# A change to a kernel

A Trainium2 kernel in Tile for eight cores. Each change is traced through the code before it is run; then its result is given, and at the end why.

## The reference

~~~python
import numpy as np
import jax
import jax.numpy as jnp
def _softmax(x, axis=-1):
    return jax.nn.softmax(x, axis=axis)
def _gelu(x):
    return jax.nn.gelu(x, approximate=True)
def _silu(x):
    return jax.nn.silu(x)
def _sigmoid(x):
    return jax.nn.sigmoid(x)
def _layernorm(x, axis=-1, eps=1e-05):
    m = jnp.mean(x, axis=axis, keepdims=True)
    v = jnp.var(x, axis=axis, keepdims=True)
    return (x - m) / jnp.sqrt(v + eps)
def _scatter_add(tgt, idx, src, axis=0):
    return tgt.at[idx].add(src)
def _segment_sum(src, seg, n):
    return jax.ops.segment_sum(src, seg, n)
kernel_name = 'mk_xattn_seq_d1_seqx_r2_59d396'
def setup_float32(seed: int=0):
    np.random.seed(seed)
    _w = jnp.asarray
    def _rec_inputs():
        import jax
        import jax.numpy as jnp
        _rk = jax.random.key(0)
        x = -0.0001548 + 1 * jax.random.normal(jax.random.fold_in(_rk, 1), (16, 100, 640), jnp.float32)
        _lenS = 100 - jax.random.randint(jax.random.fold_in(_rk, 7), (16,), 0, max(1, 100 // 4) + 1, jnp.int32)
        _lenS2 = 722 - jax.random.randint(jax.random.fold_in(_rk, 8), (16,), 0, max(1, 722 // 4) + 1, jnp.int32)
        _ctx_768P = jax.random.normal(jax.random.fold_in(_rk, 11), (16, 16, 384), jnp.float32)
        _ctx_768c = jax.random.dirichlet(jax.random.fold_in(_rk, 511), 0.3 * jnp.ones((16,), jnp.float32), (16, 722))
        _ctx_768t = jnp.einsum('bsk,bkd->bsd', _ctx_768c, _ctx_768P)
        _ctx_768t = _ctx_768t * jax.lax.rsqrt(jnp.mean(jnp.square(_ctx_768t)) + 1e-12) * 0.953939
        ctx_768 = 0.00141353 + 0.998943 * (_ctx_768t + 0.3 * jax.random.normal(jax.random.fold_in(_rk, 611), (16, 722, 384), jnp.float32))
        return (x, ctx_768)
    x, ctx_768 = _rec_inputs()
    def _L0_xattn_setup():
        import jax, jax.numpy as jnp
        import numpy as np
        HEADS = 8
        NUM_TOKENS = 4
        CROSS_ATTENTION_DIM = 384
        def _mha(q, k, v, heads=HEADS):
            B, Sq, H = q.shape
            Sk = k.shape[1]
            d = H // heads
            qh = q.reshape(B, Sq, heads, d).transpose(0, 2, 1, 3)
            kh = k.reshape(B, Sk, heads, d).transpose(0, 2, 1, 3)
            vh = v.reshape(B, Sk, heads, d).transpose(0, 2, 1, 3)
            scores = jnp.einsum('bhqd,bhkd->bhqk', qh, kh) * jnp.asarray(d, q.dtype) ** (-0.5)
            probs = jax.nn.softmax(scores, axis=-1)
            out = jnp.einsum('bhqk,bhkd->bhqd', probs, vh)
            return out.transpose(0, 2, 1, 3).reshape(B, Sq, H)
        key = jax.random.key(0)
        ks = jax.random.split(key, 10)
        B, S, H, CAD, T = (4, 512, 640, CROSS_ATTENTION_DIM, NUM_TOKENS)
        sc = 0.02
        return {'hidden_states': jax.random.normal(ks[0], (B, S, H), jnp.float32), 'encoder_hidden_states': jax.random.normal(ks[1], (B, 77 + T, CAD), jnp.float32), 'Wq': jax.random.normal(ks[2], (H, H), jnp.float32) * sc, 'Wk': jax.random.normal(ks[3], (CAD, H), jnp.float32) * sc, 'Wv': jax.random.normal(ks[4], (CAD, H), jnp.float32) * sc, 'Wq_ca': jax.random.normal(ks[5], (T, H), jnp.float32) * sc, 'Wk_ca': jax.random.normal(ks[6], (CAD, H), jnp.float32) * sc, 'Wv_ca': jax.random.normal(ks[7], (CAD, H), jnp.float32) * sc, 'Wout': jax.random.normal(ks[8], (H, H), jnp.float32) * sc, 'b_out': jnp.zeros((H,), jnp.float32)}
    _L0_xattn_all = _L0_xattn_setup()
    _L0_xattn_in = {k: v for k, v in _L0_xattn_all.items() if k in ('Wq', 'Wk', 'Wv', 'Wq_ca', 'Wk_ca', 'Wv_ca', 'Wout', 'b_out')}
    del _L0_xattn_all
    return {'x': x, 'ctx_768': ctx_768, 'L0_xattn_Wq': _L0_xattn_in['Wq'], 'L0_xattn_Wk': _L0_xattn_in['Wk'], 'L0_xattn_Wv': _L0_xattn_in['Wv'], 'L0_xattn_Wq_ca': _L0_xattn_in['Wq_ca'], 'L0_xattn_Wk_ca': _L0_xattn_in['Wk_ca'], 'L0_xattn_Wv_ca': _L0_xattn_in['Wv_ca'], 'L0_xattn_Wout': _L0_xattn_in['Wout'], 'L0_xattn_b_out': _L0_xattn_in['b_out']}
def reference_float32(x, ctx_768, L0_xattn_Wq, L0_xattn_Wk, L0_xattn_Wv, L0_xattn_Wq_ca, L0_xattn_Wk_ca, L0_xattn_Wv_ca, L0_xattn_Wout, L0_xattn_b_out):
    import jax
    import jax.numpy as jnp
    def _L0_xattn_ref(hidden_states, encoder_hidden_states, Wq, Wk, Wv, Wq_ca, Wk_ca, Wv_ca, Wout, b_out):
        import jax, jax.numpy as jnp
        import numpy as np
        HEADS = 8
        NUM_TOKENS = 4
        CROSS_ATTENTION_DIM = 384
        def _mha(q, k, v, heads=HEADS):
            B, Sq, H = q.shape
            Sk = k.shape[1]
            d = H // heads
            qh = q.reshape(B, Sq, heads, d).transpose(0, 2, 1, 3)
            kh = k.reshape(B, Sk, heads, d).transpose(0, 2, 1, 3)
            vh = v.reshape(B, Sk, heads, d).transpose(0, 2, 1, 3)
            scores = jnp.einsum('bhqd,bhkd->bhqk', qh, kh) * jnp.asarray(d, q.dtype) ** (-0.5)
            probs = jax.nn.softmax(scores, axis=-1)
            out = jnp.einsum('bhqk,bhkd->bhqd', probs, vh)
            return out.transpose(0, 2, 1, 3).reshape(B, Sq, H)
        residual = hidden_states
        unet_size = residual.shape[1]
        end_pos = encoder_hidden_states.shape[1] - NUM_TOKENS
        enc = encoder_hidden_states[:, :end_pos, :]
        ca = encoder_hidden_states[:, end_pos:, :]
        query = hidden_states @ Wq
        keyt = enc @ Wk
        valt = enc @ Wv
        hs = _mha(query, keyt, valt)
        ca_q1 = jnp.einsum('btc,th->bch', ca, Wq_ca)
        indices = np.linspace(0, CROSS_ATTENTION_DIM - 1, unet_size).astype(np.int64)
        ca_q1 = ca_q1[:, indices, :]
        ca_hs1 = _mha(ca_q1, residual, residual)
        ca_q2 = ca_hs1 @ Wq
        ca_k2 = ca @ Wk_ca
        ca_v2 = ca @ Wv_ca
        ca_hs2 = _mha(ca_q2, ca_k2, ca_v2)
        out = hs + ca_hs2
        out = out @ Wout + b_out
        out = out + residual
        return out
    x = _L0_xattn_ref(x, ctx_768, L0_xattn_Wq, L0_xattn_Wk, L0_xattn_Wv, L0_xattn_Wq_ca, L0_xattn_Wk_ca, L0_xattn_Wv_ca, L0_xattn_Wout, L0_xattn_b_out)
    return x
_drawn_inputs = setup_float32
def setup_float32(seed=0):
    import zlib
    import numpy as np
    out = dict(_drawn_inputs(seed))
    spreads = {'L0_xattn_b_out': (0.0, 0.1)}
    factors = {'L0_xattn_Wq': 8.0, 'L0_xattn_Wk': 8.0, 'L0_xattn_Wq_ca': 8.0, 'L0_xattn_Wk_ca': 8.0}
    for name, (base, spread) in spreads.items():
        noise = np.random.default_rng([zlib.crc32(name.encode()), seed]).standard_normal(out[name].shape)
        drawn = base * np.exp(spread * noise) if base else spread * noise
        out[name] = jnp.asarray(drawn.astype(out[name].dtype))
    for name, factor in factors.items():
        out[name] = (out[name] * factor).astype(out[name].dtype)
    return out
def setup_inputs():
    return {k: jnp.asarray(v).astype(jnp.bfloat16) for k, v in setup_float32(0).items()}
def reference(**inputs):
    out = reference_float32(**{k: v.astype(jnp.float32) for k, v in inputs.items()})
    return jax.tree.map(lambda v: v.astype(jnp.bfloat16), out)
~~~

## The kernel

This version passes the check below.

~~~python
import numpy as np
import ml_dtypes
import concourse.bass as bass
from concourse import mybir
from concourse.bass_isa import ReduceOp
from concourse.libnrt import get_dma_mask_from_physical, logical_to_physical_core_id
from concourse.libnrt import PhysicalAddress
F32 = mybir.dt.float32
BF16 = mybir.dt.bfloat16
ACT = mybir.ActivationFunctionType
ALU = mybir.AluOpType
AX = mybir.AxisListType
ENG = mybir.EngineType
B = 2
S = 100
H = 640
C = 384
NH = 8
D = 80
NK = 718
NT = 4
KT = 6
KOFF = [0, 128, 256, 384, 512, 590]
SCALE = float(D) ** -0.5
PIECES = []
for _j in range(5):
    for _h in range(NH):
        lo, hi = max(128 * _j, D * _h), min(128 * _j + 128, D * _h + D)
        if lo < hi:
            PIECES.append((_j, _h))
NP = len(PIECES)
def input_shard_spec():
    chip = ("core_a", "core_b", "hbm")
    return {"x": (chip, None, None), "ctx_768": (chip, None, None)}
def _masks():
    p = np.arange(128)
    mq = np.zeros((128, NP), np.float32)
    for i, (j, h) in enumerate(PIECES):
        mq[(128 * j + p) // D == h, i] = SCALE
    mh = np.zeros((128, 5, NH), np.float32)
    for j in range(5):
        for h in range(NH):
            mh[(128 * j + p) // D == h, j, h] = 1.0
    b, r, h, t = p // 64, (p // 32) % 2, (p // 4) % 8, p % 4
    mr = np.zeros((128, B, NH), np.float32)
    mv = np.zeros((128, NH), np.float32)
    for hh in range(NH):
        for bb in range(B):
            mr[(b == bb) & (r == 0) & (h == hh), bb, hh] = SCALE
        mv[h == hh, hh] = 1.0
    tail = (p >= 50).astype(np.float32).reshape(128, 1)
    return np.concatenate(
        [mq, mh.reshape(128, -1), mr.reshape(128, -1), mv, tail], axis=1
    ).astype(np.float32)
def _sel():
    idx = np.linspace(0, C - 1, S).astype(np.int64)
    s = np.zeros((C, S), np.float32)
    s[idx, np.arange(S)] = 1.0
    return s.reshape(3, 128, S).transpose(1, 0, 2).reshape(128, 3 * S)
def kernel(tc, ins, outs):
    nc = tc.nc
    x, ctx = ins["x"], ins["ctx_768"]
    out = outs[0]
    cst16 = np.concatenate([np.eye(128, dtype=np.float32), _sel()], axis=1)
    cst16_d = nc.inline_tensor(cst16.astype(ml_dtypes.bfloat16), name="cst16")
    cst32_d = nc.inline_tensor(_masks(), name="cst32")
    NM = NP + 40 + 16 + 8 + 1
    with (
        tc.tile_pool(name="w", bufs=1) as wp,
        tc.tile_pool(name="wk", bufs=2) as kp,
        tc.psum_pool(name="ps", bufs=2) as pp,
    ):
        def persist(shape, dtype, name):
            return wp.tile(shape, dtype, name=name)
        ctxn = [persist([128, KT, C], BF16, f"ctxn{b}") for b in range(B)]
        cst = persist([128, 128 + 3 * S], BF16, "cst")
        msk = persist([128, NM], F32, "msk")
        wk = persist([128, 3, H], BF16, "wk")
        wv = persist([128, 3, H], BF16, "wv")
        wq = persist([128, 5, H], BF16, "wq")
        wo = persist([128, 5, H], BF16, "wo")
        wkca = persist([128, 3, H], BF16, "wkca")
        wvca = persist([128, 3, H], BF16, "wvca")
        wqca = persist([128, H], BF16, "wqca")
        xna = persist([S, B, H], BF16, "xna")
        xn = [xna[:, b, :] for b in range(B)]
        carep = persist([128, C], BF16, "carep")
        xa = [persist([S, NH, D + 1], BF16, f"xa{b}") for b in range(B)]
        bias = persist([S, H], BF16, "bias")
        ident = cst[:, 0:128]
        def sel(c):
            return cst[:, 128 + c * S : 128 + (c + 1) * S]
        o = 0
        mq = msk[:, o : o + NP]
        o += NP
        mh = msk[:, o : o + 40].rearrange("p (j h) -> p j h", j=5)
        o += 40
        mr = msk[:, o : o + 16].rearrange("p (b h) -> p b h", b=B)
        o += 16
        mv = msk[:, o : o + 8]
        o += 8
        mtail = msk[:, o : o + 1]
        def load_ctx(b, eng):
            eng.dma_start(
                out=ctxn[b][:, 0:5, :],
                in_=ctx[b, 0:640, :].rearrange("(t p) c -> p t c", p=128),
            )
            eng.dma_start(out=ctxn[b][0:82, 5, :], in_=ctx[b, 640:722, :])
        def load_w(t, name, eng):
            eng.dma_start(out=t[:], in_=ins[name][:, :].rearrange("(k p) n -> p k n", p=128))
        junk = persist([128, 512], BF16, "junk")
        nc.vector.memset(junk[:], 0.0)
        nc.vector.memset(wqca[:], 0.0)
        nc.scalar.dma_start(out=cst[:, 0:128], in_=cst16_d[:, 0:128])
        load_ctx(0, nc.sync)
        load_w(wk, "L0_xattn_Wk", nc.sync)
        nc.scalar.dma_start(out=xna[:], in_=x[:, :, :].rearrange("b s h -> s b h"))
        nc.scalar.dma_start(out=msk[:], in_=cst32_d[:, :])
        load_w(wq, "L0_xattn_Wq", nc.sync)
        for b in range(B):
            nc.scalar.dma_start(
                out=carep[b * 64 : b * 64 + 64, :],
                in_=ctx[b, NK : NK + NT, :].unsqueeze(0).to_broadcast([16, NT, C]),
            )
        nc.scalar.dma_start(out=wqca[0:NT, :], in_=ins["L0_xattn_Wq_ca"][:, :])
        nc.sync.dma_start(
            out=bias[:], in_=ins["L0_xattn_b_out"][:].unsqueeze(0).to_broadcast([S, H])
        )
        nc.sync.dma_start(out=cst[:, 128:], in_=cst16_d[:, 128:])
        load_w(wv, "L0_xattn_Wv", nc.sync)
        load_ctx(1, nc.sync)
        load_w(wkca, "L0_xattn_Wk_ca", nc.sync)
        load_w(wvca, "L0_xattn_Wv_ca", nc.sync)
        load_w(wo, "L0_xattn_Wout", nc.sync)
        ctxT = [persist([128, 3, NK + NT], BF16, f"ctxT{b}") for b in range(B)]
        kT = [persist([128, 5, NK], BF16, f"kT{b}") for b in range(B)]
        vv = [persist([128, KT, NH, D + 1], BF16, f"vv{b}") for b in range(B)]
        xT = persist([128, 5, B * S], BF16, "xT")
        qm = persist([128, NP, B, S], BF16, "qm")
        pT = [
            [persist([128, KT, 128], BF16, f"pT{b}_{h}") for h in range(NH)]
            for b in range(B)
        ]
        p1T = [persist([S, NH, 128], BF16, f"p1T{b}") for b in range(B)]
        xb = [persist([S, H], F32, f"xb{b}") for b in range(B)]
        p2c = [persist([S, 128], BF16, f"p2c{b}") for b in range(B)]
        p2T = [persist([128, S], BF16, f"p2T{b}") for b in range(B)]
        recv = [persist([S, 7, H], BF16, f"recv{b}") for b in range(B)]
        res = [persist([S, H], BF16, f"res{b}") for b in range(B)]
        for b in range(B):
            for h in range(NH):
                nc.vector.memset(pT[b][h][:, :, S:128], 0.0)
            nc.gpsimd.memset(p1T[b][:, :, S:128], 0.0)
            nc.gpsimd.memset(p2c[b][:], 0.0)
            nc.gpsimd.memset(vv[b][:, 0:5, :, D : D + 1], 1.0)
            nc.gpsimd.memset(xa[b][:, :, D : D + 1], 1.0)
        nc.gpsimd.memset(recv[0][:].rearrange("p b c -> p (b c)").bitcast(F32), 0.0)
        nc.vector.memset(recv[1][:].rearrange("p b c -> p (b c)").bitcast(F32), 0.0)
        for b in range(B):
            nc.gpsimd.tensor_copy(
                vv[b][:, 5, :, D : D + 1], mtail.unsqueeze(1).to_broadcast([128, NH, 1])
            )
            nc.gpsimd.tensor_copy(
                xa[b][:, :, 0:D], xn[b].rearrange("p (h d) -> p h d", h=NH)
            )
        def g_tile(dtype=F32):
            return pp.tile(
                [128, 512 if dtype == F32 else 1024], dtype, name="g", tag="g", bufs=4
            )
        def s_tile():
            return pp.tile([128, 2, 512], F32, name="s", tag="s", bufs=2)
        def copy(eng, o_, i_):
            if eng is nc.scalar:
                nc.scalar.copy(o_, i_)
            else:
                nc.vector.tensor_copy(o_, i_)
        mm = nc.tensor.matmul
        def st_ctxT(b, c, eng):
            ps = g_tile(BF16)
            for t in range(KT):
                n = 128 if t < 5 else 82
                nc.tensor.transpose(
                    ps[:, t * 128 : t * 128 + n],
                    ctxn[b][0:n, t, c * 128 : c * 128 + 128],
                    ident[0:n, 0:n],
                )
            copy(eng, ctxT[b][:, c, :], ps[:, 0 : NK + NT])
        def st_k(b, j, *engs):
            for half in range(2):
                ps = g_tile()
                for c in range(3):
                    mm(
                        ps[:, 0:359],
                        wk[:, c, j * 128 : j * 128 + 128],
                        ctxT[b][:, c, half * 359 : half * 359 + 359],
                        start=(c == 0),
                        stop=(c == 2),
                    )
                copy(engs[half], kT[b][:, j, half * 359 : half * 359 + 359], ps[:, 0:359])
        def st_v(b, t, *engs):
            for half in range(2):
                ps = g_tile()
                eng = engs[half]
                for c in range(3):
                    mm(
                        ps[:, 0:320],
                        ctxT[b][:, c, KOFF[t] : KOFF[t] + 128],
                        wv[:, c, half * 320 : half * 320 + 320],
                        start=(c == 0),
                        stop=(c == 2),
                    )
                o_ = vv[b][:, t, half * 4 : half * 4 + 4, 0:D]
                i_ = ps[:, 0:320].rearrange("p (h d) -> p h d", h=4)
                if t < 5:
                    copy(eng, o_, i_)
                elif eng is nc.scalar:
                    nc.scalar.activation(o_, i_, ACT.Copy, scale=mtail)
                else:
                    nc.vector.tensor_scalar(o_, i_, mtail, None, ALU.mult)
        def st_xT():
            ps = g_tile(BF16)
            for b in range(B):
                for k in range(5):
                    nc.tensor.transpose(
                        ps[:, k * 200 + b * S : k * 200 + b * S + S],
                        xn[b][:, k * 128 : k * 128 + 128],
                        ident[0:S, 0:S],
                    )
            copy(nc.vector, xT[:].rearrange("p k n -> p (k n)"), ps[:, 0:1000])
        def st_q(j):
            ps = g_tile()
            for k in range(5):
                mm(
                    ps[:, 0:200],
                    wq[:, k, j * 128 : j * 128 + 128],
                    xT[:, k, :],
                    start=(k == 0),
                    stop=(k == 4),
                )
            idx = [i for i, (jj, _) in enumerate(PIECES) if jj == j]
            p0, n = idx[0], len(idx)
            nc.vector.tensor_tensor(
                qm[:, p0 : p0 + n, :, :].rearrange("p n b q -> p n (b q)"),
                ps[:, 0:200].unsqueeze(1).to_broadcast([128, n, 200]),
                mq[:, p0 : p0 + n].unsqueeze(2).to_broadcast([128, n, 200]),
                ALU.mult,
            )
        pend = {}
        def st_s(b, h):
            ps = s_tile()
            pcs = [(i, j) for i, (j, hh) in enumerate(PIECES) if hh == h]
            for t in range(KT):
                for n, (i, j) in enumerate(pcs):
                    mm(
                        ps[:, t // 3, (t % 3) * S : (t % 3) * S + S],
                        kT[b][:, j, KOFF[t] : KOFF[t] + 128],
                        qm[:, i, b, :],
                        start=(n == 0),
                        stop=(n == len(pcs) - 1),
                    )
            mx = kp.tile([128, S], F32, name="mx", bufs=3)
            nc.vector.tensor_reduce(
                mx[:],
                ps[:, :, 0:300].rearrange("p a (t q) -> p q a t", t=3),
                AX.XY,
                ALU.max,
            )
            gx = kp.tile([128, S], F32, name="gx", bufs=3)
            nc.gpsimd.partition_all_reduce(gx[:], mx[:], 128, ReduceOp.max)
            pend[(b, h)] = (ps, gx)
        def st_e(b, h):
            ps, gx = pend.pop((b, h))
            sd = kp.tile([128, KT, S], F32, name="sd", bufs=3)
            nc.vector.tensor_tensor(
                sd[:].rearrange("p (a t) q -> p a t q", a=2),
                ps[:, :, 0:300].rearrange("p a (t q) -> p a t q", t=3),
                gx[:].unsqueeze(1).unsqueeze(1).to_broadcast([128, 2, 3, S]),
                ALU.subtract,
            )
            nc.scalar.activation(pT[b][h][:, :, 0:S], sd[:], ACT.Exp)
        hs = [None] * B
        hsT = [None] * B
        def st_pv(b, heads):
            ps = g_tile()
            if heads[0] == 0:
                hs[b] = kp.tile([S, H], BF16, name="hs")
            for i, h in enumerate(heads):
                for t in range(KT):
                    mm(
                        ps[:, i * 81 : i * 81 + 81],
                        pT[b][h][:, t, :],
                        vv[b][:, t, h, :],
                        start=(t == 0),
                        stop=(t == KT - 1),
                    )
            norm(ps, hs[b][:, heads[0] * D : (heads[-1] + 1) * D], len(heads))
        def norm(ps, dst, n):
            o4 = ps[0:S, 0 : n * 81].rearrange("p (h d) -> p h d", h=n)
            ri = kp.tile([S, n, 1], F32, name=f"ri{n}")
            nc.vector.reciprocal(ri[:], o4[:, :, D : D + 1])
            nc.vector.tensor_tensor(
                dst.rearrange("p (h d) -> p h d", h=n),
                o4[:, :, 0:D],
                ri[:].to_broadcast([S, n, D]),
                ALU.mult,
            )
        def st_hsT(b, js, eng):
            ps = g_tile()
            if js[0] == 0:
                hsT[b] = kp.tile([128, 5, S], BF16, name="hsT")
            n = len(js)
            for i, j in enumerate(js):
                mm(
                    ps[:, i * S : i * S + S],
                    hs[b][:, j * 128 : j * 128 + 128],
                    ident[0:S, 0:S],
                    start=True,
                    stop=False,
                )
                mm(
                    ps[:, i * S : i * S + S],
                    v2bd[:, j * 128 : j * 128 + 128],
                    p2T[b][:],
                    start=False,
                    stop=True,
                )
            copy(
                eng,
                hsT[b][:, js[0] : js[0] + n, :].rearrange("p j q -> p (j q)"),
                ps[:, 0 : n * S],
            )
        wps = {}
        def st_wo(b, half, js):
            if js[0] == 0:
                wps[(b, half)] = g_tile()
            ps2 = wps[(b, half)]
            hf = slice(half * 320, half * 320 + 320)
            for j in js:
                mm(
                    ps2[0:S, 0:320],
                    hsT[b][:, j, :],
                    wo[:, j, hf],
                    start=(j == 0),
                    stop=(j == 4),
                )
            if js[-1] == 4:
                nc.vector.tensor_tensor(
                    res[b][:, hf], ps2[0:S, 0:320], xb[b][:, hf], ALU.add
                )
        caT = persist([128, 3, 128], BF16, "caT")
        wbd = persist([128, 5, 4, NH, NT], BF16, "wbd")
        caG = [persist([128, NH, S], BF16, f"caG{b}") for b in range(B)]
        zz_l = persist([128, S], BF16, "zz_l")
        p1 = [None] * B
        hh1 = [None] * B
        k2bd = [persist([128, 5, NH, NT], BF16, f"k2bd{b}") for b in range(B)]
        v2bd = persist([128, H], BF16, "v2bd")
        hs1T = persist([128, 5, B * S], BF16, "hs1T")
        q2T = persist([128, 5, B * S], BF16, "q2T")
        def ca_T():
            psx = g_tile(BF16)
            for c in range(3):
                nc.tensor.transpose(
                    psx[:, c * 128 : c * 128 + 128], carep[:, c * 128 : c * 128 + 128], ident
                )
            copy(nc.scalar, caT[:].rearrange("p c n -> p (c n)"), psx[:, 0:384])
        def ca_w():
            ps = g_tile()
            for j in range(5):
                mm(
                    ps[:, j * NT : j * NT + NT],
                    wqca[:, j * 128 : j * 128 + 128],
                    ident[:, 0:NT],
                    start=True,
                    stop=True,
                )
            for r in range(4):
                nc.vector.tensor_tensor(
                    wbd[:, :, r, :, :],
                    ps[:, 0:20].rearrange("p (j t) -> p j t", j=5).unsqueeze(2).to_broadcast([128, 5, NH, NT]),
                    mh.unsqueeze(3).to_broadcast([128, 5, NH, NT]),
                    ALU.mult,
                )
        def ca_g():
            ps = g_tile()
            for c in range(3):
                mm(ps[:, 0:S], caT[:, c, :], sel(c), start=(c == 0), stop=(c == 2))
            copy(nc.scalar, zz_l[:], ps[:, 0:S])
        def ca_z():
            ps = g_tile()
            for j in range(5):
                mm(
                    ps[:, 0:200],
                    wbd[:, j, :, :, :].rearrange("p r h t -> p (r h t)"),
                    xT[:, j, :],
                    start=(j == 0),
                    stop=(j == 4),
                )
            for b in range(B):
                nc.vector.tensor_tensor(
                    caG[b][:],
                    ps[:, b * S : b * S + S].unsqueeze(1).to_broadcast([128, NH, S]),
                    mr[:, b, :].unsqueeze(2).to_broadcast([128, NH, S]),
                    ALU.mult,
                )
        def st_xb():
            for b in range(B):
                nc.vector.tensor_tensor(xb[b][:], xn[b], bias[:], ALU.add)
        def warm(n):
            ps = g_tile()
            for _ in range(n):
                mm(ps[:], junk[:, 0:128], junk[:], start=True, stop=True)
        def ca_kv():
            ps = g_tile()
            for j in range(5):
                for c in range(3):
                    mm(
                        ps[:, j * 8 : j * 8 + 8],
                        wkca[:, c, j * 128 : j * 128 + 128],
                        caT[:, c, :].rearrange("p (b g t) -> p b g t", b=B, g=16)[:, :, 0, :],
                        start=(c == 0),
                        stop=(c == 2),
                    )
            for b in range(B):
                nc.vector.tensor_tensor(
                    k2bd[b][:],
                    ps[:, 0:40].rearrange("p (j b t) -> p j b t", j=5, b=B)[:, :, b, :].unsqueeze(2).to_broadcast([128, 5, NH, NT]),
                    mh.unsqueeze(3).to_broadcast([128, 5, NH, NT]),
                    ALU.mult,
                )
            for half in range(2):
                ps = g_tile()
                for c in range(3):
                    mm(
                        ps[:, 0:320],
                        caT[:, c, :],
                        wvca[:, c, half * 320 : half * 320 + 320],
                        start=(c == 0),
                        stop=(c == 2),
                    )
                nc.vector.tensor_tensor(
                    v2bd[:, half * 320 : half * 320 + 320].rearrange("p (h d) -> p h d", h=4),
                    ps[:, 0:320].rearrange("p (h d) -> p h d", h=4),
                    mv[:, half * 4 : half * 4 + 4].unsqueeze(2).to_broadcast([128, 4, D]),
                    ALU.mult,
                )
        def ca_s1(b):
            p1[b] = kp.tile([S, NH, S], BF16, name="p1")
            for half in range(2):
                ps = g_tile()
                mm(
                    ps[0:S, 0:400],
                    zz_l[:],
                    caG[b][:, half * 4 : half * 4 + 4, :].rearrange("p h q -> p (h q)"),
                    start=True,
                    stop=True,
                )
                v = ps[0:S, 0:400].rearrange("p (h k) -> p h k", h=4)
                m1 = kp.tile([S, 4], F32, name="m1")
                nc.vector.tensor_reduce(m1[:], v, AX.X, ALU.max)
                d1 = kp.tile([S, 4, S], F32, name="d1")
                nc.vector.tensor_tensor(
                    d1[:], v, m1[:].unsqueeze(2).to_broadcast([S, 4, S]), ALU.subtract
                )
                nc.scalar.activation(p1[b][:, half * 4 : half * 4 + 4, :], d1[:], ACT.Exp)
        def ca_p1T(b):
            ps = g_tile(BF16)
            for h in range(NH):
                nc.tensor.transpose(ps[0:S, h * S : h * S + S], p1[b][:, h, :], ident[0:S, 0:S])
            copy(
                nc.scalar,
                p1T[b][:, :, 0:S],
                ps[0:S, 0:800].rearrange("p (h q) -> p h q", h=NH),
            )
        def ca_hs1(b):
            hh1[b] = kp.tile([S, H], BF16, name="h1")
            for half in range(2):
                ps = g_tile()
                for hh in range(4):
                    h = half * 4 + hh
                    mm(
                        ps[:, hh * 81 : hh * 81 + 81],
                        p1T[b][:, h, :],
                        xa[b][:, h, :],
                        start=True,
                        stop=True,
                    )
                norm(ps, hh1[b][:, half * 320 : half * 320 + 320], 4)
        def ca_hs1T(b):
            h1 = hh1[b]
            ps2 = g_tile(BF16)
            for k in range(5):
                nc.tensor.transpose(
                    ps2[:, k * S : k * S + S], h1[:, k * 128 : k * 128 + 128], ident[0:S, 0:S]
                )
            copy(
                nc.scalar,
                hs1T[:, :, b * S : b * S + S],
                ps2[:, 0:500].rearrange("p (k q) -> p k q", k=5),
            )
        def ca_q2(j):
            ps = g_tile()
            for k in range(5):
                mm(
                    ps[:, 0:200],
                    wq[:, k, j * 128 : j * 128 + 128],
                    hs1T[:, k, :],
                    start=(k == 0),
                    stop=(k == 4),
                )
            nc.scalar.mul(q2T[:, j, :], ps[:, 0:200], SCALE)
        def ca_s2():
            ps = g_tile()
            for b in range(B):
                for j in range(5):
                    mm(
                        ps[0:S, b * 32 : b * 32 + 32],
                        q2T[:, j, b * S : b * S + S],
                        k2bd[b][:, j, :, :].rearrange("p h t -> p (h t)"),
                        start=(j == 0),
                        stop=(j == 4),
                    )
            v = ps[0:S, 0:64].rearrange("p (g t) -> p g t", t=NT)
            m2 = kp.tile([S, 16], F32, name="m2")
            nc.vector.tensor_reduce(m2[:], v, AX.X, ALU.max)
            e2 = kp.tile([S, 16, NT], F32, name="e2")
            nc.vector.tensor_tensor(
                e2[:], v, m2[:].unsqueeze(2).to_broadcast([S, 16, NT]), ALU.subtract
            )
            nc.scalar.activation(e2[:], e2[:], ACT.Exp)
            l2 = kp.tile([S, 16], F32, name="l2")
            nc.vector.tensor_reduce(l2[:], e2[:], AX.X, ALU.add)
            r2 = kp.tile([S, 16], F32, name="r2")
            nc.vector.reciprocal(r2[:], l2[:])
            for b in range(B):
                nc.vector.tensor_tensor(
                    p2c[b][:, b * 64 : b * 64 + 32].rearrange("p (g t) -> p g t", t=NT),
                    e2[:, b * 8 : b * 8 + 8, :],
                    r2[:, b * 8 : b * 8 + 8].unsqueeze(2).to_broadcast([S, 8, NT]),
                    ALU.mult,
                )
        def ca_p2T():
            ps2 = g_tile(BF16)
            for b in range(B):
                nc.tensor.transpose(ps2[:, b * S : b * S + S], p2c[b][:], ident[0:S, 0:S])
            for b in range(B):
                copy(nc.scalar, p2T[b][:], ps2[:, b * S : b * S + S])
        groups = [list(range(8))]
        def send(cc, b):
            sem = cc.sems[b]
            for arm in tc.SwitchCoreId([ENG.Pool], n=512):
                rank = arm.logical % 8
                base = arm.logical - rank
                def phys(r):
                    return logical_to_physical_core_id(base + r, arm.node_id_4)
                root = PhysicalAddress.from_phys(phys(0), node_id=arm.node_id_4)
                if rank != 0:
                    cc.remote_dma(
                        recv[b][:, rank - 1, :],
                        res[b][:],
                        remote_sem=sem,
                        pid=root.pnc,
                        routing_id=arm.pa.rid,
                        dma_engine_mask=get_dma_mask_from_physical(arm.pa.phys, phys(0)),
                    )
                else:
                    total = sum(
                        get_dma_mask_from_physical(phys(r), phys(0)).bit_count()
                        for r in range(1, 8)
                    )
                    cc.wait_entry_barrier(synchronizes=[recv[0][:], recv[1][:]])
                    cc.wait_inc(sem, total, acquire=[recv[b][:]])
            nc.sync.dma_start(
                out=out[2:16, :, :].rearrange("(r b) q n -> b q r n", b=B)[b],
                in_=recv[b][:],
            )
        V, A = nc.vector, nc.scalar
        with tc.collective(replica_groups=groups, shared_outs=[recv[0][:], recv[1][:]], sems=2) as cc:
            with tc.manual_schedule(engines={ENG.PE, ENG.DVE, ENG.Activation, ENG.Pool}):
                warm(16)
                st_ctxT(0, 0, A)
                st_ctxT(0, 1, V)
                st_ctxT(0, 2, A)
                st_k(0, 0, A, V)
                st_xT()
                st_k(0, 1, A, V)
                st_k(0, 2, A, V)
                st_q(0)
                st_q(1)
                ca_T()
                ca_w()
                st_s(0, 0)
                st_q(2)
                st_xb()
                st_k(0, 3, A, A)
                ca_g()
                st_e(0, 0)
                st_s(0, 1)
                st_q(3)
                st_v(0, 0, A, A)
                st_e(0, 1)
                st_s(0, 2)
                st_k(0, 4, A, A)
                st_q(4)
                st_e(0, 2)
                st_s(0, 3)
                st_v(0, 1, A, A)
                st_v(0, 2, A, V)
                st_e(0, 3)
                st_s(0, 4)
                st_v(0, 3, A, A)
                st_ctxT(1, 0, V)
                st_e(0, 4)
                st_s(0, 5)
                st_ctxT(1, 1, A)
                st_ctxT(1, 2, V)
                st_v(0, 4, A, A)
                st_e(0, 5)
                st_s(0, 6)
                st_k(1, 0, A, A)
                st_v(0, 5, A, V)
                st_e(0, 6)
                st_s(0, 7)
                st_k(1, 1, A, A)
                ca_z()
                st_e(0, 7)
                st_s(1, 0)
                st_k(1, 2, A, A)
                ca_s1(0)
                st_e(1, 0)
                st_s(1, 1)
                st_k(1, 3, A, A)
                ca_s1(1)
                st_e(1, 1)
                st_s(1, 2)
                ca_p1T(0)
                st_k(1, 4, A, A)
                st_e(1, 2)
                st_s(1, 3)
                ca_hs1(0)
                ca_p1T(1)
                st_pv(0, (0, 1, 2, 3, 4))
                st_e(1, 3)
                st_s(1, 4)
                ca_hs1T(0)
                ca_hs1(1)
                st_pv(0, (5, 6, 7))
                st_e(1, 4)
                st_s(1, 5)
                st_v(1, 0, A, A)
                ca_hs1T(1)
                ca_kv()
                st_e(1, 5)
                st_s(1, 6)
                ca_q2(0)
                ca_q2(1)
                st_v(1, 1, A, A)
                ca_q2(2)
                ca_q2(3)
                st_e(1, 6)
                st_s(1, 7)
                ca_q2(4)
                st_v(1, 2, A, A)
                ca_s2()
                st_v(1, 3, A, A)
                st_e(1, 7)
                ca_p2T()
                st_v(1, 4, A, V)
                st_hsT(0, (0, 1, 2), A)
                st_hsT(0, (3, 4), A)
                st_v(1, 5, A, V)
                st_wo(0, 0, range(5))
                st_wo(0, 1, range(5))
                st_pv(1, (0, 1, 2, 3, 4))
                st_pv(1, (5, 6, 7))
                st_hsT(1, (0, 1, 2), A)
                st_wo(1, 0, (0, 1, 2))
                st_wo(1, 1, (0, 1, 2))
                st_hsT(1, (3, 4), A)
                st_wo(1, 0, (3, 4))
                st_wo(1, 1, (3, 4))
            for b in range(B):
                nc.scalar.dma_start(out=out[b, :, :], in_=res[b][:])
            send(cc, 0)
            send(cc, 1)
~~~

## The check

Each version is built for the chip and then run in the instruction-level simulator with its race detector on. The run must end, and the outputs must be finite and agree with the reference within bounds. A version can fail by a data race, a semaphore race, a deadlock, NaN or inf, wrong values, a read of memory that it has not written, or a refusal by the build. The simulator fills memory that was never written with NaN and refuses most reads of bytes that still belong to an earlier tile. Tile gives a tile its slot at its first write; tiles of one tag take their slots in the order in which the code first writes them, while other ready work may be reordered; a deadlock over slots is found when the kernel is built.

## Change 1, to the kernel above

~~~diff
--- before.py
+++ after.py
@@ -457,12 +457,14 @@
                 )
                 v = ps[0:S, 0:400].rearrange("p (h k) -> p h k", h=4)
                 m1 = kp.tile([S, 4], F32, name="m1")
-                nc.vector.tensor_reduce(m1[:], v, AX.X, ALU.max)
-                d1 = kp.tile([S, 4, S], F32, name="d1")
-                nc.vector.tensor_tensor(
-                    d1[:], v, m1[:].unsqueeze(2).to_broadcast([S, 4, S]), ALU.subtract
-                )
-                nc.scalar.activation(p1[b][:, half * 4 : half * 4 + 4, :], d1[:], ACT.Exp)
+                nc.vector.tensor_reduce(m1[:], v, AX.X, ALU.max, negate=True)
+                for hh in range(4):
+                    nc.scalar.activation(
+                        p1[b][:, half * 4 + hh, :],
+                        v[:, hh, :],
+                        ACT.Exp,
+                        bias=m1[:, hh : hh + 1],
+                    )
         def ca_p1T(b):
             ps = g_tile(BF16)
             for h in range(NH):
@@ -591,7 +593,6 @@
                 ca_w()
                 st_s(0, 0)
                 st_q(2)
-                st_xb()
                 st_k(0, 3, A, A)
                 ca_g()
                 st_e(0, 0)
@@ -605,71 +606,72 @@
                 st_e(0, 2)
                 st_s(0, 3)
                 st_v(0, 1, A, A)
-                st_v(0, 2, A, V)
+                st_v(0, 2, A, A)
                 st_e(0, 3)
                 st_s(0, 4)
                 st_v(0, 3, A, A)
                 st_ctxT(1, 0, V)
                 st_e(0, 4)
                 st_s(0, 5)
-                st_ctxT(1, 1, A)
+                ca_z()
+                st_v(0, 4, A, A)
+                st_ctxT(1, 1, V)
                 st_ctxT(1, 2, V)
-                st_v(0, 4, A, A)
                 st_e(0, 5)
                 st_s(0, 6)
                 st_k(1, 0, A, A)
                 st_v(0, 5, A, V)
                 st_e(0, 6)
                 st_s(0, 7)
+                ca_s1(0)
                 st_k(1, 1, A, A)
-                ca_z()
                 st_e(0, 7)
                 st_s(1, 0)
                 st_k(1, 2, A, A)
-                ca_s1(0)
+                ca_p1T(0)
                 st_e(1, 0)
                 st_s(1, 1)
+                ca_s1(1)
                 st_k(1, 3, A, A)
-                ca_s1(1)
                 st_e(1, 1)
                 st_s(1, 2)
-                ca_p1T(0)
+                ca_hs1(0)
                 st_k(1, 4, A, A)
+                st_xb()
                 st_e(1, 2)
                 st_s(1, 3)
-                ca_hs1(0)
                 ca_p1T(1)
                 st_pv(0, (0, 1, 2, 3, 4))
+                ca_hs1T(0)
                 st_e(1, 3)
                 st_s(1, 4)
-                ca_hs1T(0)
                 ca_hs1(1)
                 st_pv(0, (5, 6, 7))
+                st_v(1, 0, A, A)
                 st_e(1, 4)
                 st_s(1, 5)
-                st_v(1, 0, A, A)
                 ca_hs1T(1)
+                st_v(1, 1, A, A)
                 ca_kv()
                 st_e(1, 5)
                 st_s(1, 6)
                 ca_q2(0)
                 ca_q2(1)
-                st_v(1, 1, A, A)
                 ca_q2(2)
                 ca_q2(3)
+                ca_q2(4)
                 st_e(1, 6)
                 st_s(1, 7)
-                ca_q2(4)
+                ca_s2()
                 st_v(1, 2, A, A)
-                ca_s2()
-                st_v(1, 3, A, A)
                 st_e(1, 7)
                 ca_p2T()
+                st_v(1, 3, A, A)
+                st_hsT(0, (0, 1, 2), V)
+                st_hsT(0, (3, 4), A)
                 st_v(1, 4, A, V)
-                st_hsT(0, (0, 1, 2), A)
-                st_hsT(0, (3, 4), A)
+                st_wo(0, 0, range(5))
                 st_v(1, 5, A, V)
-                st_wo(0, 0, range(5))
                 st_wo(0, 1, range(5))
                 st_pv(1, (0, 1, 2, 3, 4))
                 st_pv(1, (5, 6, 7))
@@ -679,7 +681,5 @@
                 st_hsT(1, (3, 4), A)
                 st_wo(1, 0, (3, 4))
                 st_wo(1, 1, (3, 4))
-            for b in range(B):
-                nc.scalar.dma_start(out=out[b, :, :], in_=res[b][:])
             send(cc, 0)
             send(cc, 1)
~~~

### Trace

1. The diff, hunk by hunk.
 - `ca_s1`: `tensor_reduce` into `m1` gains `negate=True`. Tag `d1`, its subtract and the single `[S, 4, S]` Exp go. Four ScalarE Exps read PSUM `v[:, hh, :]`, with bias `m1[:, hh : hh + 1]`, and write `p1[b][:, half * 4 + hh, :]`.
 - `st_xb()` leaves its early place.
 - The schedule list is reordered: `ca_z`, `ca_s1`, `ca_p1T`, `ca_hs1`, `ca_hs1T`, `ca_q2(4)`, `ca_s2`, several `st_v`, `st_ctxT(1, 1)`, `st_hsT(0, ...)` and `st_wo(0, 0)` move. Some copy engines switch between A and V. `st_xb()` reappears after `st_k(1, 4)`.
 - The tail: the loop `nc.scalar.dma_start(out=out[b, :, :], in_=res[b][:])` is removed. Nothing takes its place in the hunk.

2. `ca_s1` arithmetic. For b=0, half=0, `ps[0:S, 0:400]` holds four heads of 100 columns. `m1` is [100, 4] F32 and now holds minus the maximum. The Trainium skill (ScalarE: Activation LUTs) gives ACTIVATE as func(scale * in + bias), so with the default scale this is exp(v - max), the same value as before. The four writes go to heads 0, 1, 2, 3; for half=1 they go to 4, 5, 6, 7. Every column of `p1[b]` (8 × 100) is written before `ca_p1T` transposes it.

3. Are the new operands legal? ScalarE may read F32 from PSUM. The output is bf16 in SBUF, so the 4-byte write rule of PSUM does not apply. The bias is an SBUF [100, 1] pointer starting on partition 0, as the input does. Is there a bank conflict between the VectorE reduce and the ScalarE reads of one bank? ScalarE needs `m1`, which the reduce writes, so the reduce has completed before the first Exp starts. The matmul precedes both by data. The slot's next writer waits for the release of the tile, which depends on all its accessors, the four Exps included. No overlap remains.

4. Softmax normalisation after `d1` goes: `norm` divides by the column that comes from `xa[b][:, :, D : D + 1]` = 1.0. It does not depend on `d1`. No other line names `d1`.

5. Does the new order read something before its writer?
 - `ca_z()` follows `st_s(0, 5)`. It reads `wbd` (from `ca_w`, before `st_s(0, 0)`), `xT` (from `st_xT`) and `mr` (a load). Its outputs `caG[0]` and `caG[1]` precede `ca_s1(0)`, after `st_s(0, 7)`, and `ca_s1(1)`, after `st_s(1, 1)`. `zz_l` comes from `ca_g`, early.
 - `ca_p1T(0)` comes after `ca_s1(0)`; `ca_hs1(0)` after that; `ca_hs1T(0)` later. For b=1: `ca_s1(1)`, `ca_p1T(1)`, `ca_hs1(1)`, `ca_hs1T(1)` stand in that order.
 - `ca_q2(0)` to `ca_q2(4)` follow `ca_hs1T(1)`; `ca_s2` follows `ca_q2(4)` and `ca_kv`; `ca_p2T` follows `ca_s2`; `st_hsT(0, ...)` follows `ca_p2T`, and `v2bd` is written in `ca_kv`.
 - `st_xb` is before `st_wo(0, 0)`, the first reader of `xb`.
 Each read still stands behind its writer.

6. Main chain. `st_ctxT(1, 0)`, `(1, 1)`, `(1, 2)` all precede `st_k(1, 0)`. Head 1 covers 80 to 159, thus j=0 and 1, and `st_k(1, 1)` is before `st_s(1, 1)`. Head 4 covers 320 to 399, j=2 and 3, and `st_k(1, 3)` is before `st_s(1, 2)`. Head 6 covers 480 to 559, j=3 and 4, with `st_k(1, 4)` before `st_s(1, 3)`. `st_v(0, 0..5)` all precede `st_pv(0, ...)`; `st_v(1, 0..5)` are all listed before `st_pv(1, ...)`. No call is lost: `st_v(1, 3)`, `(1, 4)` and `(1, 5)` are still there.

7. Slots. Can tag `g` (4 slots, one bank each) jam under the manual order? Most stages write one tile and read it in the same stage. Only `wps` spans stages: `st_wo(1, 0)` and `st_wo(1, 1)` hold two while `st_hsT(1, (3, 4))` takes a third. That is 3 of 4. `st_wo(0, 0)` now finishes with `range(5)` before `st_v(1, 5)` begins, so nothing is held there. Tag `s` has 2 slots, and each `st_e` stands between the surrounding `st_s` pairs, so at most two are pending: after `st_s(0, 1)`, `st_e(0, 0)` was already listed. `p1` has 2 slots and two tiles in all; `h1` and `hs` likewise. No cycle over slots appears.

8. Moved engine arguments. `st_hsT(0, (0, 1, 2), V)` passes `nc.vector`, and `copy` then uses `tensor_copy` from PSUM F32 to SBUF bf16, a legal form. `st_v(0, 2, A, A)` has t=2 < 5, so `copy` takes the scalar branch. `st_ctxT(1, 1, V)` copies a BF16 PSUM tile by VectorE, and reads of any dtype are allowed.

9. The removed tail. Who writes `out[0:2]` now? The remaining stores are in `send`: `out=out[2:16, :, :].rearrange("(r b) q n -> b q r n", b=B)[b]`. With b=0, r=0..6 the rows are 2, 4, ..., 14; with b=1 they are 3, 5, ..., 15. Together these are 2 to 15, never 0 or 1.

10. Could `recv` carry rank 0's rows? It is `[S, 7, H]`, and the sends land in `recv[b][:, rank - 1, :]` for ranks 1 to 7, that is slots 0 to 6. The branch for rank 0 is only the barrier and `wait_inc`, with no store of `res`. So on rank 0 `res[0]` and `res[1]` are computed and read by nobody. The removed loop was the only writer of rows 0 and 1, and no hunk alters `send`.

11. Consequence: batches 0 and 1 of the 16 stay as they were allocated on every core. The check fills never-written memory with NaN, so 2 × 100 × 640 elements of the output are NaN when it is compared. No instruction reads those rows, so no refused read comes before it; the run itself ends, since the semaphores of `send` do not depend on the removed stores.

12. Weighing. The riskiest new access in the computation, ScalarE on the `g` bank after the VectorE reduce, is closed by the dependence on `m1`. The missing stores are certain on every schedule and show as NaN in the final output. The forecast is NaN in rows 0 and 1, ahead of plain wrong values, since the rows hold fill and not finite data.

Verdict before the run: it produces NaN or inf (chance of passing: 3 in 100).

### Result

The version gave wrong values.

~~~text
AssertionError: relative error 3.520896e-01 > 2e-2
assert 0.3520896014498916 < 0.02
~~~

## Trying a fix

Steps 9 and 10 found it: rows 0 and 1 of `out` have no writer. Two of 16 batches, likely left at zero rather than NaN, give about sqrt(2/16) = 0.354, near the reported 0.3520896 against 0.02. A repair must store `res[0]` and `res[1]` there.

~~~diff
--- before.py
+++ after.py
@@ -682,4 +682,6 @@
                 st_wo(1, 0, (3, 4))
                 st_wo(1, 1, (3, 4))
+            for b in range(B):
+                nc.scalar.dma_start(out=out[b, :, :], in_=res[b][:])
             send(cc, 0)
             send(cc, 1)
~~~

The two stores fill rows 0 and 1 from `res`, and the stores in `send` fill 2 to 15, so all 16 batches have a writer. The stores only read `res`, as the sends do, and take no new slot. The remaining risk is a small error in the new Exp form that the large one hid, but 0.352 lies so close to the share of two empty batches that little room is left for it. Chance of passing: 95 in 100.

The patched version passed the check.

The run confirms that the two restored stores are enough; the patched version was not run on a chip. It cures the fault and adds no order beyond what those stores need. It gives up one part of the change, the removal of the loop. The result does not print what rows 0 and 1 held, and the reordering and the new `ca_s1` were not tested alone.

## Why change 1 failed

The deciding rule is the code's: each output row needs a store. Before the change, `send` could safely begin at `out[2:16]`, because the removed loop filled the other two rows. In the arm for rank 0, `cc.wait_inc` declares the count that the semaphore will gain and stores nothing. A chip would be harmed too, since no instruction there writes these rows either; what they would hold is not run.

The trace in hindsight. Step 11 went wrong on how the fault shows: "The check fills never-written memory with NaN, so 2 × 100 × 640 elements of the output are NaN when it is compared". It carried the statement about simulator memory over to the kernel's output tensor without checking that this buffer starts the same way. The finite error shows that it did not in this run. Step 11 should have kept the missing store as certain and left NaN against wrong values open, with the share of two empty batches in 16 as the estimate for zero-filled rows.

Step 12 then ranked NaN ahead of wrong values on that assumption alone. The trace named no second fault, and the patched version keeps the rest of the change.

To carry over. When a change removes a store to the output, list the rows that the remaining stores cover. Settle separately what an unwritten output row holds before forecasting NaN instead of wrong values.
